# A change to a kernel

A Trainium2 kernel in raw Bass. Each change is traced through the code before it is run; then its result is given, and at the end why.

## The inputs

From the reference program:

~~~python
kernel_name = 'mk_decoder_postln_d1_seqx_r4_7e9924'
~~~

The reference program's inputs, by name, type and shape:

~~~text
x: float32 [4, 1024, 256]
ctx_1024: float32 [4, 77, 256]
L0_attn_w_q: float32 [256, 256]
L0_attn_w_k: float32 [256, 256]
L0_attn_w_v: float32 [256, 256]
L0_attn_w_o: float32 [256, 256]
L0_xattn_Wq: float32 [256, 256]
L0_xattn_bq: float32 [256]
L0_xattn_Wk: float32 [256, 256]
L0_xattn_bk: float32 [256]
L0_xattn_Wv: float32 [256, 256]
L0_xattn_bv: float32 [256]
L0_ffn_gate_w: float32 [256, 8]
L0_ffn_gate_b: float32 [8]
L0_ffn_w1: float32 [8, 256, 1024]
L0_ffn_b1: float32 [8, 1024]
L0_ffn_w2: float32 [8, 1024, 256]
L0_ffn_b2: float32 [8, 256]
~~~

## The kernel

This version passes the check below. Parts that the changes do not touch are left out, as marked.

~~~python
from contextlib import ExitStack
import numpy as np
import concourse.bass as bass
from concourse import mybir
F32, BF16 = mybir.dt.float32, mybir.dt.bfloat16
I32, U32 = mybir.dt.int32, mybir.dt.uint32
ALU, ACT, AX = mybir.AluOpType, mybir.ActivationFunctionType, mybir.AxisListType
P = 128
B, S, D = 4, 1024, 256
C = 77
CP = 96
H, HD = 16, 16
NE, F = 8, 1024
KD = D // P
TB = S // P
NT = B * TB
FT = F // P
NH = B * H
EPS = 1e-5
BETA = D ** -0.5
STACK = 6 * HD
FULL = STACK + 3
ROWS_E = B * S + P
# ... lines 24 to 28 left out
PER = H // KD
# ... lines 30 to 32 left out
class Ticks:
    def __init__(self, sem, per=0, by=1, credit=0):
        self.sem, self.per, self.by, self.credit = sem, per, by, credit
    def value(self, it, k):
        return it * (self.per * self.by) + (k + self.credit) * self.by
    def wait(self, eng, it, k):
# ... lines 39 to 41 left out
        eng.wait_ge(self.sem, v)
def settle(eng, sem):
    eng.sem_inc(sem, 1)
def build_program(nc, x, xT, wqT, wkT, wvT, woT, ctxT, cWqT, cbq, cWk, cbk, cWv, cbv,
                  gate_w, gate_b, w1, b1T, w2, b2, eye, lower, steps, out):
    g = Shared()
    g.x, g.xT, g.wqT, g.wkT, g.wvT, g.woT = x, xT, wqT, wkT, wvT, woT
# ... lines 49 to 53 left out
    with ExitStack() as st:
        def sb(n, s, d=F32): return st.enter_context(nc.sbuf_tensor(n, s, d))
        def sem(n, **kw): return Ticks(st.enter_context(nc.semaphore(n)), **kw)
        g.ident = sb("ident", [P, P])
        g.below = sb("below", [P, P])
        g.ones = sb("ones", [P, P])
        g.step_c = sb("step_c", [P, steps.shape[1]])
        g.run = sb("run", [P, NE])
# ... lines 62 to 78 left out
        at = 0
        for name, n in (("iota8", NE), ("region", NE), ("tiles", FFN_TILES), ("token", NT),
                        ("pads", NE + SPARE), ("anew", NE * (TB + 1))):
            g.col[name] = slice(at, at + n)
            at += n
        stream(nc, g)
def stream(nc, g):
# ... lines 86 to 92 left out
    RING = 4
    HALF = S // 2
    SCALE = float(HD) ** -0.5
    VW = 32
    GROUPS = 8
# ... lines 98 to 111 left out
    GATE = slice(D, D + NE)
    RANK = [slice(D + NE + i * TB * NE, D + NE + (i + 1) * TB * NE) for i in range(2)]
    Q_ROWS, K_ROWS = "lmh", "hml"
# ... lines 115 to 131 left out
    def feeds(p):
        turn, s = divmod(p, TURN)
        return (0, 3).index(s) if turn == TURNS - 1 and s in (0, 3) else None
    def in_pa(n):
        return n >= 2 * (PAIRS - LEAD) + 2
    def group(b, i):
        c, m = (i // 4, i // 2 % 2) if b else (i // 2 % 2, i // 4)
        return c, m, i % 2
    def nth(b, i):
        return (b - 1) * TB + i + 1
    with ExitStack() as st:
        def sb(n, s, d=F32): return st.enter_context(nc.sbuf_tensor(n, s, d))
        def ps(n, s, d=F32): return st.enter_context(nc.psum_tensor(n, s, d))
        def sem(n): return st.enter_context(nc.semaphore(n))
        q_dram = nc.dram_tensor("q_parts", [NH, 3 * HD, S], BF16).ap()
        k_dram = nc.dram_tensor("k_parts", [NH, 3 * HD, S], BF16).ap()
        o_dram = nc.dram_tensor("attention_out", [NH, P, QC], F32).ap()
        m_dram = nc.dram_tensor("minus_maxima", [NH, 32, P], BF16).ap()
        r_dram = nc.dram_tensor("reciprocals", [NH // PER, P, S // HD], F32).ap()
        def room(at, n):
            return g.arena[:, at:at + n]
        qs = [room(1024 * i, 512).bitcast(BF16)[0:FULL, :] for i in range(RING)]
        ks = [room(1024 * i + 512, 512).bitcast(BF16)[0:FULL, :] for i in range(RING)]
        ex_room = room(4096, 4096)
        ex = ex_room.rearrange("p (n s) -> p n s", n=4)
        v_all = room(8192, 4096).rearrange("p (h t d) -> p h t d", h=2 * H, t=TB)
        part = room(12288, 1536).bitcast(BF16).rearrange("p (w a c) -> p w a c", w=2, a=3)
# ... lines 159 to 162 left out
        w_qk = spaces[0][:, :].rearrange("p (w k d) -> p w k d", w=2, k=KD)
# ... lines 164 to 176 left out
        o_sums = [sb(f"o_sums{i}", [P, S // HD]) for i in range(2)]
# ... lines 178 to 181 left out
        x0 = g.flat[:, 0:KD * S].rearrange("p (k s) -> p k s", k=KD)
        late = [ex_room[:, 768 * i:768 * (i + 1)] for i in range(5)] + [o_rep[:, 0:768]]
        first_part = [part[:, i] for i in range(2)] + [ap.bitcast(BF16).rearrange("p (a c) -> p a c", a=3) for ap in late]
        spare_rows = g.flat[:, KD * S:KD * S + SPARE * PAYLOAD].rearrange("p (e w) -> p e w", w=PAYLOAD)
        pad_rows = [g.flat[:, KD * S + at:KD * S + at + PAYLOAD] for at in range(0, NE * (D - 4), D - 4)]
# ... lines 187 to 217 left out
        full = cum
        b2_sb = sb("b2_sb", [P, NE, D])
        xg = [sb(f"xg{i}", [P, PAYLOAD]) for i in range(XS)]
        y_tag = [sb(f"y_tag{i}", [P, 2], I32) for i in range(TAGS)]
        early_room, late_room = xg[2][:, :], x1[:, :, :].rearrange("p i d -> p (i d)")
        xgT = [sb(f"xgT{i}", [P, KD, P]) for i in range(2)]
        w1_e = g.flat[:, 0:KD * F].rearrange("p (k f) -> p k f", k=KD)
        hT = [spaces[i][:, :].rearrange("p (f t) -> p f t", f=FT) for i in range(2)]
        y = [spaces[2][:, i * D:(i + 1) * D] for i in range(2)]
        xr = g.x2_tiles
        c_stats = spaces[2][:, 512:704].rearrange("p (j s) -> p j s", j=NT)
        c_mv = spaces[2][:, 704:768].rearrange("p (j s) -> p j s", j=NT)
        c_dev, c_rstd = (spaces[2][:, 768 + i * NT:768 + (i + 1) * NT] for i in range(2))
        pa = [ps(f"pa{i}", [P, S]) for i in range(2)]
        pb = [ps(f"pb{i}", [P, HALF]) for i in range(2)]
        po = ps("po", [P, HALF])
        px = ps("px", [P, HALF])
        banks = [px, po, pb[0], pb[1]]
        def score_bank(n, half):
            return pa[n % 2][:, half * HALF:(half + 1) * HALF] if in_pa(n) else pb[half][:, :]
        def ex_of(n):
            return spaces[n % 4 * 2][:, :] if n >= MOVED and n % 4 < 2 else ex[:, n % 4]
        def proj_bank(j):
            return (pb[0] if j == MAIN_PROJ else px)[:, 0:D]
# ... lines 242 to 248 stand in the diff
        loaded = [sem(f"loaded{i}") for i in range(RING)]
        neg_stored = [sem(f"neg_stored{i}") for i in range(2)]
        rows_in = [sem(f"rows_in{i}") for i in range(RING)]
        o_stored = [sem(f"o_stored{i}") for i in range(2)]
        o_back, sums_back = ([sem(f"{n}{i}") for i in range(2)] for n in ("o_back", "sums_back"))
        recs_stored, reps_in = sem("recs_stored"), sem("reps_in")
        x1_in = [sem(f"x1_in{i}") for i in range(XR)]
        x2_out = [sem(f"x2_out{i}") for i in range(B)]
        dump_out, spare_in, pads_in = sem("dump_out"), sem("spare_in"), sem("pads_in")
        first_rows, second_rows = ([sem(f"{n}{i}") for i in range(B)] for n in ("first_rows", "second_rows"))
        first_made, first_h, first_rest, first_m, first_l, first_v = (
            sem(f"first_{n}") for n in ("made", "h", "rest", "m", "l", "v"))
        qk_made, v_made, h_done, v_done, rest_done, m_done, l_done = (
            sem(n) for n in ("qk_made", "v_made", "h_done", "v_done", "rest_done", "m_done", "l_done"))
        weights_mm, weights_made = sem("weights_mm"), sem("weights_made")
        a_done, max_done, b_done, e_done, pv_done = (sem(n) for n in ("a_done", "max_done", "b_done", "e_done", "pv_done"))
        v_ready, neg_split, neg_t, o_out = sem("v_ready"), sem("neg_split"), sem("neg_t"), sem("o_out")
        rec_made, scaled = sem("rec_made"), sem("scaled")
        projected, turned_1, scored, p_turned, crossed, turned_2, gated, ranked = (
            sem(n) for n in ("projected", "turned_1", "scored", "p_turned", "crossed", "turned_2", "gated", "ranked"))
        b_copied, soft_done, p_copied, c_copied, gap_exped = (
            sem(n) for n in ("b_copied", "soft_done", "p_copied", "c_copied", "gap_exped"))
        added, stat_1_done, aggr_1_done, norm_1_done = sem("added"), sem("stat_1"), sem("aggr_1"), sem("norm_1")
        cmax_done, crec_done, mixed, stat_2_done, aggr_2_done, norm_2_done = (
            sem(n) for n in ("cmax", "crec", "mixed", "stat_2", "aggr_2", "norm_2"))
        logits_done, top_done, index_done = sem("logits"), sem("top"), sem("index")
        var_1_done, rstd_1_done, var_2_done, rstd_2_done, reweighted = (
            sem(n) for n in ("var_1", "rstd_1", "var_2", "rstd_2", "reweighted"))
        route = sem("route")
        ROUTE = ["top_f", "hot_0", "hot_1", "both", "gap", "count_0", "count", "rank", "base", "run", "pos", "region",
                 "pick_0", "sum_0", "pick_1", "sum_1", "pos_i", "one_plus", "w_first", "w_second", "token", "weight"]
        set_up, spare_set, pads_set, pads_at = sem("set_up"), sem("spare_set"), sem("pads_set"), sem("pads_at")
        table_1, table_2 = sem("table_1"), sem("table_2")
        TABLE = ["full_i", "shift", "tiles", "cum", "past", "expert", "weighted", "before", "row", "rows_128", "row_at",
                 "expert_at", "left_1", "left_2", "early"]
        TABLE_2 = ["full_i", "shift", "tiles", "late", "cum", "step", "step_last", "step_tiles", "past", "expert", "weighted",
                   "before", "row", "row_0", "rows_128", "row_at", "expert_at"]
        turned_x, half_done, up_done, down_done = (sem(n) for n in ("turned_x", "half_done", "up_done", "down_done"))
        x_taken, relu_done = sem("x_taken"), sem("relu_done")
        w1_copied, kept, raw_done, result_done = sem("w1_copied"), sem("kept"), sem("raw"), sem("result")
        xg_in = [sem(f"xg_in{i}") for i in range(XS)]
        y_out = [sem(f"y_out{i}") for i in range(TAGS)]
        b2_in = sem("b2_in")
        settled_pool, settled_act = sem("settled_pool"), sem("settled_act")
        sums_in = [sem(f"sums_in{n}") for n in range(NG)]
        c_stat, c_aggr, c_var, c_rstd_done, c_normed, out_stored = (
# ... lines 295 to 300 stand in the diff
            top_row = X_ROWS - P if which == 0 else NE - 1
            return eng.value_load(g.table[0:1, which, tile:tile + 1], min_val=0, max_val=top_row)
        def wide(ap, tile_last, n):
            return (ap.rearrange("p (o e) -> p o e", o=1) if tile_last else ap.rearrange("p (t o) -> p t o", o=1)
                    ).to_broadcast([P, n, NE])
        def rows_of(dram, n):
            return dram[n * GT * P:(n + 1) * GT * P, :].rearrange("(p t) d -> p t d", t=GT)
        SET_UP = RING + 7
        def routed(b, name):
            return b * len(ROUTE) + ROUTE.index(name) + 1
        def read_by(p):
            s = p % TURN
            j, before = tile_of(p)
            b = next_batch(p)
            if weights_step(p) is not None:
                return weights_made, weights_step(p) + 1
            if feeds(p) is not None:
                return x_taken, feeds(p) + 1
            if s == 0 and b:
                return rest_done, nth(b, p // TURN % TB)
            if s == 1 and before is not None:
                return c_copied, before + 1
            if s == 2 and j is not None:
                if ranks_step(p) is not None:
                    return route, routed(ranks_step(p), "rank")
                return (logits_done, before + 1) if before is not None else (added, j + 1)
            if s == 3 and b:
                return v_done, nth(b, p // TURN % TB)
            if s >= 4 and j is not None:
                return ((b_copied, j + 1), (soft_done, j + 1), (p_copied, j + 1), (mixed, j + 1))[s - 4]
            return None
        with nc.Block() as block:
# ... lines 333 to 353 stand in the diff
                        sp.wait_ge(b_done, 2 * TB * (i - RING + 1))
                        settle(sp, g.settled_dma)
                    if i % PER == 0:
                        for which in range(2):
                            if b == 0:
# ... lines 359 to 370 stand in the diff
                                 neg_turned[i % 2][:, :]).then_inc(neg_stored[i % 2], 16)
                def load_rows(i):
                    sp.wait_ge(neg_stored[i % 2], 16 * (i // 2 + 1))
                    sp.dma_start(qs[i % RING][STACK:FULL, :], m_dram[i, 0:3 * TB].rearrange("(a t) p -> a (t p)", a=3)
                                 ).then_inc(rows_in[i % RING], 16)
                def store_out(i):
                    sp.wait_ge(o_out, i + 1)
                    sp.dma_start(o_dram[i], o_sb[i % 2][:, :]).then_inc(o_stored[i % 2], 16)
                def load_out(i):
                    n, h = divmod(i, PER)
                    b, k = divmod(n, KD)
                    sp.wait_ge(o_stored[i % 2], 16 * (i // 2 + 1))
                    if i == 0:
                        sp.wait_ge(first_made, GROUPS + TB)
                    if i == H:
                        sp.wait_ge(spare_in, 16)
                    if h == 0 and n >= 2:
                        sp.wait_ge(scaled, n - 1)
                    if h == 0 and b >= 2:
                        sp.wait_ge(projected, TB * (b - 1))
                    settle(sp, g.settled_dma)
                    by_dim = o_dram[i].rearrange("(j c) q -> c j q", j=4)
                    sp.dma_start(g.attn_t[HD * h:HD * (h + 1), b % 2, k, :].rearrange("c (j q) -> c j q", j=4), by_dim[0:HD]
                                 ).then_inc(o_back[n % 2], 16)
                    sp.dma_start(o_sums[n % 2][HD * h:HD * (h + 1), :], by_dim[HD].rearrange("j (x q) -> j x q", x=4)
# ... lines 396 to 399 left out
                def load_reps(n):
# ... lines 401 to 404 left out
                    by_head = r_dram[n].rearrange("(h c) q -> h (c q)", h=PER).rearrange("h (o s) -> h o s", o=1)
                    sp.dma_start(o_rep[:, :], by_head.to_broadcast([PER, HD, S])).then_inc(reps_in, 16)
                def load_x(n):
                    b, c = n // 2 + 1, n % 2
                    if n:
                        sp.wait_ge(v_made, 4 * n)
                        settle(sp, g.settled_dma)
                    for k in range(KD):
                        sp.dma_start(xs[:, k, :], g.xT[k * P:(k + 1) * P, b * S + c * HALF:b * S + (c + 1) * HALF]
                                     ).then_inc(x_next, 16)
                def load_x1(j):
                    if j >= XR:
                        sp.wait_ge(mixed, j - XR + 1)
                        settle(sp, g.settled_dma)
                    sp.dma_start(x1[:, j % XR, :], g.x[j * P:(j + 1) * P, :]).then_inc(x1_in[j % XR], 16)
                def store_x2(j):
                    b, t = divmod(j, TB)
                    sp.wait_ge(norm_2_done, j + 1)
                    sp.dma_start(g.x2_dram[j * P:(j + 1) * P, :], pay[b % 2][:, t, 0:D]).then_inc(x2_out[b], 16)
                def load_w1(n):
                    if n == 0:
                        sp.wait_ge(weights_made, WEIGHTS)
                        settle(sp, g.settled_dma)
                    sp.dma_start(g.w1_sb[:, n // KD, n % KD, :], g.w1[n // KD, n % KD * P:(n % KD + 1) * P, :]
                                 ).then_inc(g.w1_in.sem, 16)
                def load_xg(tile):
                    row = number(sp, tile, 0)
                    if tile >= XS:
                        sp.wait_ge(kept, tile - XS + 1)
# ... lines 434 to 452 stand in the diff
                load_rows(0)
                for i in range(NH):
                    turn, late_half = divmod(i, 2)
                    n, s = divmod(i, PER)
                    if i + 3 < NH:
                        load(i + 3)
                    if late_half and turn % 4 == 3 and (c := turn // 4 + 1) < 2 * (B - 1):
                        load_x(c)
                    if i + 1 < NH:
                        store_neg(i + 1)
                    if n and s == 1:
                        spread_recs(n - 1)
                    if i == NH - 1:
                        sp.wait_ge(v_ready, NH)
                        settle(sp, g.settled_dma)
                        load_w2(sp, 5)
                        sp.wait_ge(b_done, 2 * TB * (NH - 2))
                        settle(sp, g.settled_dma)
                        load_w2(sp, 0)
                        sp.wait_ge(pv_done, MOVED // 2 - 1)
                        settle(sp, g.settled_dma)
                        load_w2(sp, 2)
                    if i:
                        store_out(i - 1)
                    if i + 1 < NH:
                        load_rows(i + 1)
                    if n and s == 1:
                        if n == 1:
                            for m in range(KD):
                                for which in range(2):
                                    sp.wait_ge(first_out[m][which], 96)
# ... lines 484 to 486 left out
                    b = i // H + 1
                    if late_half and b < B:
                        store_group(b, turn % TB)
# ... lines 490 to 494 left out
                    if i == 4:
                        sp.wait_ge(spare_set, 2)
                        rows = NE * ROWS_E
                        sp.dma_start(g.xe_dram[rows:rows + SPARE * P, :].rearrange("(k p) d -> p k d", p=P), spare_rows
# ... lines 499 to 504 left out
                    if H <= i < H + g.w1_loads:
                        load_w1(i - H)
                    if i == H + g.w1_loads:
# ... lines 508 to 519 left out
                    if i == 3 * H + 3:
                        for which in range(2):
                            sp.wait_ge(parts_out[which], 48 * 4 * (B - 1))
                        sp.wait_ge(v_ready, 3 * H)
# ... lines 524 to 532 left out
                spread_recs(NH // PER - 1)
                load_reps(NH // PER - 1)
                for tile in range(FFN_TILES):
                    j = NT - TB + tile - SHIFT
                    if 0 < tile < FFN_TILES - XS:
                        if tile + XS == EARLY:
                            sp.wait_ge(table_2, len(TABLE_2))
                            for b in range(2, B):
                                sp.wait_ge(second_rows[b], 16 * TB)
                            sp.wait_ge(pads_in, 16 * NE)
                        load_xg(tile + XS)
                    if MAIN_PROJ < j < NT - 1:
                        load_x1(j + 1)
                    if MAIN_PROJ < j <= NT:
                        store_x2(j - 1)
                    if tile == TB + SHIFT + 3:
                        sp.wait_ge(pads_set, 1)
                        sp.wait_ge(pads_at, 1)
                        for e in range(NE):
                            row = sp.value_load(pad_i[0:1, e:e + 1], min_val=0, max_val=X_ROWS - P)
                            sp.dma_start(g.xe_dram[bass.ds(row, P), :], pad_rows[e]).then_inc(pads_in, 16)
                for i in range(TAGS):
                    sp.wait_ge(y_out[i], 16 * len(range(i, FFN_TILES, TAGS)))
                for n in range(NG):
                    settle(sp, g.settled_dma)
                    sp.dma_start(xr[:, n * GT:(n + 1) * GT, :], rows_of(g.x2_dram, n)).then_inc(sums_in[n], 16)
            @block.gpsimd
            def _(pool):
# ... lines 561 to 566 stand in the diff
                pool.dma_start(c_bk[:, :], g.cbk).then_inc(cross_in, 16)
                pool.dma_start(c_bq[:, :], g.cbq).then_inc(cross_in, 16)
                pool.dma_start(c_bv[:, :], g.cbv.rearrange("(a n) -> a n", a=1)).then_inc(cross_in, 16)
                pool.wait_ge(set_up, SET_UP)
                def values(i):
                    b = i // H
                    if i >= 2:
                        pool.wait_ge(pv_done, HP * (i - 1))
                    if i == 0:
                        pool.wait_ge(first_v, TB)
                    elif i % H == 0:
                        pool.wait_ge(v_done, TB * b)
                    pool.tensor_tensor(vs[i % 2][:, :, 0:HD], v_all[:, i % (2 * H)], one.rearrange("p (t d) -> p t d", t=TB),
                                       ALU.mult).then_inc(v_ready, 1)
                def split(i):
                    pool.wait_ge(max_done, TB * (i + 1))
                    if i >= 2:
                        pool.wait_ge(neg_t, i - 1)
                    parts = [neg_parts[i % 2][:, TB * a:TB * (a + 1)] for a in range(3)]
                    src = neg[i % 2][:, :]
                    pool.tensor_tensor(parts[0], src, one[:, 0:TB], ALU.mult).then_inc(neg_split, 1)
                    pool.wait_ge(neg_split, 4 * i + 1)
                    pool.tensor_tensor(left[:, :], src, parts[0], ALU.subtract).then_inc(neg_split, 1)
                    pool.wait_ge(neg_split, 4 * i + 2)
                    pool.tensor_tensor(parts[1], left[:, :], one[:, 0:TB], ALU.mult).then_inc(neg_split, 1)
                    pool.wait_ge(neg_split, 4 * i + 3)
                    pool.tensor_tensor(parts[2], left[:, :], parts[1], ALU.subtract).then_inc(neg_split, 1)
                def lower_parts(b, i):
                    which = i % 2
                    n = nth(b, i)
                    pool.wait_ge(rest_done, n)
                    pool.tensor_copy(part[:, which, 1, :], rest[:, n % 2, :]).then_inc(m_done, 1)
                    pool.wait_ge(m_done, n)
                    pool.tensor_tensor(part[:, which, 2, :], rest[:, n % 2, :], part[:, which, 1, :], ALU.subtract
                                       ).then_inc(l_done, 1)
                def scale_heads(n):
                    b, k = divmod(n, KD)
                    pool.wait_ge(o_back[n % 2], 16 * PER * (n // 2 + 1))
# ... lines 605 to 644 left out
                for p in range(PAIRS):
# ... lines 646 to 658 left out
                    n, r = divmod(p, HP * PER)
# ... lines 660 to 663 left out
                    if done >= 0 and s in (2, 3, 5, 6):
                        t = 2 * (2, 3, 5, 6).index(s)
# ... lines 666 to 686 left out
                for tile in range(FFN_TILES):
                    j = NT - TB + tile - SHIFT
                    since = tile - SHIFT
                    if tile == 1:
                        scale_heads(NH // PER - 1)
# ... lines 692 to 714 left out
                for n in range(NG):
                    own = slice(n * GT, (n + 1) * GT)
# ... lines 717 to 721 left out
            def _(pe):
                def whole(out, lhsT, rhs, start, stop):
                    return pe.matmul(out, lhsT, rhs, start=start, stop=stop)
                def quarters(out, lhsT, rhs, start, stop):
                    m = lhsT.shape[1]
                    for at in range(0, m, 32):
                        end = min(at + 32, m)
                        mm = pe.matmul(out[at:end], lhsT[:, at:end], rhs, start=start, stop=stop, tile_position=(0, at))
                    return mm
                def project_qk(product, out, x, cols, m, which):
                    for k in range(KD):
                        mm = product(out[:, :], w_qk[:, which, k, m * P:(m + 1) * P], x[:, k, cols], k == 0, k == KD - 1)
                    return mm
                def project_v(product, out, x, at):
                    for k in range(KD):
                        mm = product(out[:, 0:D], x[:, k, at:at + P], w_v[:, k, :], k == 0, k == KD - 1)
                    return mm
                def cross_weights(i):
# ... lines 740 to 751 left out
                    else:
                        b = i - 2 * KD - 1
                        for k in range(KD):
                            whole(px[0:C, 0:D], c_x[:, k, b * C:(b + 1) * C], c_w[:, 2, k, :], k == 0, False)
                        mm = whole(px[0:C, 0:D], g.ones[0:1, 0:C], c_bv[:, :], False, True)
                    mm.then_inc(weights_mm, 1)
                def proj(j):
# ... lines 759 to 762 left out
                    product = quarters if j <= MAIN_PROJ else whole
# ... lines 764 to 771 left out
                def score(j):
                    pe.wait_ge(b_copied, j + 1)
                    cols = slice(j // TB * C, j // TB * C + C)
                    out = px[:, 0:C]
                    product = quarters if j < MAIN_PROJ else whole
                    for k in range(KD):
                        product(out, turned_b[:, k, :], fold[:, k, cols], k == 0, False)
                    product(out, g.ones[:, :], fold_b[:, cols], False, True).then_inc(scored, 1)
# ... lines 780 to 782 left out
                def cross(j):
                    pe.wait_ge(p_copied, j + 1)
                    product = quarters if j < MAIN_PROJ else whole
# ... lines 786 to 793 left out
                def gate(j):
                    pe.wait_ge(c_copied, j + 1)
                    product = quarters if j < MAIN_GATE else whole
# ... lines 797 to 799 left out
                def ranks(b):
                    pe.wait_ge(route, routed(b, "both"))
                    flat = both[:, :, :].rearrange("p t e -> p (t e)")
                    product = quarters if b < B - 2 else whole
                    product(px[:, RANK[0]], g.below[:, :], flat, True, True)
                    product(px[:, RANK[1]], g.ones[:, :], flat, True, True).then_inc(ranked, 1)
# ... lines 806 to 814 left out
                def side(p):
# ... lines 816 to 827 left out
                    elif s == 0:
                        c, m, which = group(b, turn % TB)
                        pe.wait_ge(x_next, 32 * (2 * (b - 1) + c + 1))
                        project_qk(quarters, px, xs, slice(0, HALF), m, which).then_inc(qk_made, 1)
# ... lines 832 to 849 left out
                def score_max(n):
                    i, t = divmod(n, TB)
                    if t == 0:
                        pe.wait_ge(loaded[i % RING], 96 * (i // RING + 1))
                    if n >= 2:
                        pe.wait_ge(max_done, n - 1)
                    for half in range(2):
                        mm = quarters(pa[n % 2][:, half * HALF:(half + 1) * HALF],
                                      qs[i % RING][0:STACK, t * P:(t + 1) * P],
                                      ks[i % RING][0:STACK, half * HALF:(half + 1) * HALF], True, True)
                    mm.then_inc(a_done, 1)
                def score_exp(n, half):
                    i, t = divmod(n, TB)
                    if t == 0 and half == 0:
                        pe.wait_ge(rows_in[i % RING], 16 * (i // RING + 1))
                    if in_pa(n):
                        pe.wait_ge(max_done, NH * TB - 1 + n % 2)
                        pe.wait_ge(e_done, 2 * n - 3 + half)
                    elif n:
                        pe.wait_ge(e_done, 2 * n - 1 + half)
                    quarters(score_bank(n, half), ks[i % RING][:, t * P:(t + 1) * P],
                             qs[i % RING][:, half * HALF:(half + 1) * HALF], True, True).then_inc(b_done, 1)
                def sums(n):
                    i, t = divmod(n, TB)
                    if t == 0:
                        pe.wait_ge(v_ready, i + 1)
                        if i:
                            pe.wait_ge(o_out, i)
                    pe.wait_ge(e_done, 2 * n + 2)
                    for j in range(4):
                        mm = pe.matmul(po[32 * j:32 * j + VW, 0:QC], vs[i % 2][:, t, :],
                                       ex_of(n)[:, j * QC:(j + 1) * QC], start=t == 0, stop=t == TB - 1,
# ... lines 882 to 891 stand in the diff
                        pe.wait_ge(first_rest, i - 3)
                    project_qk(whole, banks[i % 4], x0, slice(c * HALF, (c + 1) * HALF), m, which).then_inc(first_made, 1)
                pe.wait_ge(v_in, 16)
                for t in range(TB):
                    if t < 4:
                        pe.wait_ge(first_rest, t + 5)
                    else:
                        pe.wait_ge(first_v, t - 3)
                    project_v(whole, banks[t % 4], x0, t * P).then_inc(first_made, 1)
                pe.wait_ge(set_up, SET_UP)
                for n in range(2 * LEAD):
                    score_max(n)
                pe.wait_ge(first_v, TB)
                for p in range(PAIRS):
                    score_exp(2 * p, 0)
                    if p:
                        sums(2 * p - 2)
                    score_exp(2 * p, 1)
                    if p:
                        sums(2 * p - 1)
                    score_exp(2 * p + 1, 0)
                    if p + LEAD < PAIRS:
                        score_max(2 * (p + LEAD))
                    score_exp(2 * p + 1, 1)
                    side(p)
# ... lines 917 to 993 left out
            def _(act):
                def first_high(i):
                    act.wait_ge(first_made, i + 1)
                    act.copy(first_part[i][:, 0, :], banks[i % 4][:, :]).then_inc(first_h, 1)
                def first_middle(i):
                    act.wait_ge(first_rest, i + 1)
                    act.copy(first_part[i][:, 1, :], rest[:, i % 2, :]).then_inc(first_m, 1)
                def take_v(out, b, t, signal):
                    act.copy(v_all[:, b % 2 * H:(b % 2 + 1) * H, t, :], out[:, 0:D].rearrange("p (h d) -> p h d", h=H)
                             ).then_inc(signal, 1)
                def exponentials(n):
                    for half in range(2):
# ... lines 1006 to 1008 left out
                        if n == MOVED and half == 0:
                            act.wait_ge(scaled, NH // PER - 1)
                        act.activation(ex_of(n)[:, half * HALF:(half + 1) * HALF], score_bank(n, half), ACT.Exp,
# ... lines 1012 to 1017 left out
                def high_part(b, i):
                    which = i % 2
                    n = nth(b, i)
                    act.wait_ge(qk_made, n)
                    if n > 2:
                        act.wait_ge(parts_out[which], 48 * ((n - 1) // 2))
                    else:
                        act.wait_ge(first_out[0][which], 96)
                    act.copy(part[:, which, 0, :], px[:, :]).then_inc(h_done, 1)
# ... lines 1027 to 1056 left out
                def behind(p):
                    turn, s = divmod(p, TURN)
                    j, before = tile_of(p)
                    b = next_batch(p)
                    n = weights_step(p)
                    if n is not None:
                        if n < KD:
                            act.wait_ge(weights_mm, n + 1)
                            act.activation(c_k[:, n, :], px[:, 0:B * C], ACT.Identity, bias=c_bk[:, n:n + 1]
                                           ).then_inc(weights_made, 1)
                    elif feeds(p) is not None:
                        copy_x(feeds(p))
                    elif s == 0 and b:
                        high_part(b, turn % TB)
                    elif s == 1 and before is not None:
                        copy_2(before)
                    elif s == 3 and b:
                        i = turn % TB
                        act.wait_ge(v_made, nth(b, i))
                        if i == 0 and b >= 2:
                            act.wait_ge(v_ready, H * (b - 1))
                        take_v(px, b, i, v_done)
                    elif s == 4 and j is not None:
                        copy_1(j)
                    elif s == 6 and j is not None:
                        copy_p(j)
                    if s == 5 and j is not None:
                        soft(j)
# ... lines 1085 to 1095 stand in the diff
                for m in range(KD):
                    for which in range(2):
                        act.wait_ge(first_out[m][which], 96)
                for p in range(PAIRS):
                    exponentials(2 * p)
                    if p and p % HP == 0:
                        take_output(p // HP - 1)
                    exponentials(2 * p + 1)
                    behind(p)
                act.wait_ge(b_done, 2 * NH * TB)
                settle(act, settled_act)
                load_w2(act, 1, halves[1])
                take_output(NH - 1)
                settle(act, settled_act)
                load_w2(act, 3)
                def relu(tile):
                    e = number(act, tile, 1)
                    act.wait_ge(up_done, tile + 1)
                    if tile >= 2:
                        act.wait_ge(down_done, tile - 1)
                    for f in range(FT):
                        ins = act.activation(hT[tile % 2][:, f, :], pH[tile % 2][:, f, :], ACT.Relu,
                                             bias=g.b1_sb[:, bass.ds(e * FT + f, 1)])
                    ins.then_inc(relu_done, 1)
                act.wait_ge(table_1, len(TABLE))
# ... lines 1121 to 1149 left out
            def _(dve):
                def first_remainder(i):
                    dve.wait_ge(first_h, i + 1)
                    if i >= 2:
                        dve.wait_ge(first_l, i - 1)
                    dve.tensor_tensor(rest[:, i % 2, :], banks[i % 4][:, :], first_part[i][:, 0, :], ALU.subtract
                                      ).then_inc(first_rest, 1)
                def first_low(i):
                    dve.wait_ge(first_m, i + 1)
                    dve.tensor_tensor(first_part[i][:, 2, :], rest[:, i % 2, :], first_part[i][:, 1, :], ALU.subtract
                                      ).then_inc(first_l, 1)
                def remainder(b, i):
                    which = i % 2
                    n = nth(b, i)
                    dve.wait_ge(h_done, n)
                    if n > 2:
                        dve.wait_ge(l_done, n - 2)
                    dve.tensor_tensor(rest[:, n % 2, :], px[:, :], part[:, which, 0, :], ALU.subtract).then_inc(rest_done, 1)
# ... lines 1168 to 1187 left out
                def reciprocals(n):
                    dve.wait_ge(sums_back[n % 2], 16 * PER * (n // 2 + 1))
# ... lines 1190 to 1286 left out
                def rows(b):
# ... lines 1288 to 1311 left out
                def tabled_1(name):
                    return TABLE.index(name) + 1
                def tabled_2(name):
                    return TABLE_2.index(name) + 1
                def early_tiles(stage):
# ... lines 1317 to 1320 left out
                    if stage == 0:
# ... lines 1322 to 1329 left out
                        dve.tensor_tensor_scan(cum[:, :], g.ones[:, 0:NE], tiles[:, :], 0.0, ALU.mult, ALU.add).then_inc(table_1, 1)
# ... lines 1331 to 1354 left out
                def late_tiles(stage):
# ... lines 1356 to 1359 left out
                    if stage == 0:
# ... lines 1361 to 1370 left out
                        dve.tensor_tensor_scan(cum[:, :], g.ones[:, 0:NE], tiles[:, :], 0.0, ALU.mult, ALU.add).then_inc(table_2, 1)
# ... lines 1372 to 1402 left out
                def side_taken(p):
# ... lines 1404 to 1438 left out
                    if s == 6:
# ... lines 1440 to 1443 left out
                        if done >= 0 and since == 1:
                            rows(done)
# ... lines 1446 to 1448 left out
                    if turn == TURNS - 3 and s in (1, 4, 5, 6):
                        early_tiles((1, 4, 5, 6).index(s))
                def copy_w1(tile, k, e):
                    if tile:
                        dve.wait_ge((half_done, up_done)[k], tile)
                    dve.tensor_copy(w1_e[:, k], g.w1_sb[:, bass.ds(e, 1), k].rearrange("p e f -> p (e f)")).then_inc(w1_copied, 1)
                dve.memset(g.ones[:, :], 1.0).then_inc(set_up, 1)
                for i in range(2):
                    dve.memset(vs[i][:, :, HD:VW], 1.0).then_inc(set_up, 1)
                    dve.memset(neg_parts[i][:, :], 0.0).then_inc(set_up, 1)
                for i in range(RING):
                    dve.memset(ks[i][STACK:FULL, :], 1.0).then_inc(set_up, 1)
                dve.memset(g.run[:, :], 0.0)
                dve.memset(pr[:, C:CP], 0.0)
                dve.memset(fold_b[:, :], 0.0)
                dve.memset(cv[64:CP, :, :], 0.0).then_inc(g.settled, 1)
                dve.memset(g.neg_half[:, :], -0.5).then_inc(set_up, 1)
                dve.memset(eps[:, :], EPS).then_inc(set_up, 1)
                for i in range(GROUPS):
                    first_remainder(i)
                    if i:
                        first_low(i - 1)
                first_low(GROUPS - 1)
                for i in range(2):
                    dve.memset(pay[i][:, :, D:PAYLOAD], 0.0)
# ... lines 1474 to 1480 stand in the diff
                        maxima(2 * (p + LEAD))
                    if p == PAIRS - 1:
                        g.w1_in.wait(dve, 0, g.w1_loads)
                        e = number(dve, 0, 1)
                        dve.wait_ge(projected, MAIN_PROJ + 1)
                        for k in range(KD):
                            copy_w1(0, k, e)
                    side_taken(p)
                    if p + LEAD < PAIRS:
                        maxima(2 * (p + LEAD) + 1)
                    i, s = divmod(p, HP)
                    if s == 0 and i + 1 < NH:
                        turn_neg(i + 1)
                    n, s = divmod(p, HP * PER)
                    if n and s == HP + 1:
                        reciprocals(n - 1)
                    if p == 8:
                        dve.wait_ge(const_in, 16 * CONSTANTS)
                        dve.wait_ge(spare_set, 1)
                        dve.tensor_copy(spare_rows[:, :, D].bitcast(I32), g.step_c[:, g.col["pads"]][:, NE:NE + SPARE]
                                        ).then_inc(spare_set, 1)
                def keep(tile):
                    dve.wait_ge(xg_in[tile % XS], 16 * (tile // XS + 1))
                    if tile >= TAGS:
                        dve.wait_ge(y_out[tile % TAGS], 16 * (tile // TAGS))
# ... lines 1506 to 1526 left out
                reciprocals(NH // PER - 1)
                dve.wait_ge(b2_in, 16)
                for tile in range(FFN_TILES):
# ... lines 1530 to 1557 left out
                    if tile == 1:
                        dve.wait_ge(scaled, NH // PER)
                        result(0)
                    if tile == SHIFT + 1:
                        positions(B - 2)
                        rows(B - 2)
# ... lines 1564 to 1577 left out
                    if tile == TB + SHIFT + 1:
                        counts(B - 1)
                        positions(B - 1)
                        rows(B - 1)
# ... lines 1582 to 1603 left out
def kernel(**inputs):
# ... lines 1605 to 1617 left out
    arrays = {
        "x": lay(a["x"].reshape(B * S, D)),
        "xT": lay(a["x"].reshape(B * S, D).T),
        "wqT": lay(a["L0_attn_w_q"].T), "wkT": lay(a["L0_attn_w_k"].T),
# ... lines 1622 to 1630 left out
        "eye": np.eye(P, dtype=f32), "lower": np.triu(np.ones((P, P), f32), 1), "steps": steps,
# ... lines 1632 to 1639 left out
~~~

## The check

Each version is built for the chip and then run in the instruction-level simulator with its race detector on. The run must end, and the outputs must be finite and agree with the reference within bounds. A version can fail by a data race, a semaphore race, a deadlock, NaN or inf, wrong values, a read of memory that it has not written, or a refusal by the build. The simulator fills memory that was never written with NaN and refuses most reads of bytes that still belong to an earlier tile. The race detector takes semaphore waits and drains, with what follows from them, as order. Queue order serves between TensorE's matmuls and transposes, except in the row-tile case below; on another engine it does not order a compute instruction's write after an earlier compute instruction's read, whatever the distance. It also counts as data races, when nothing orders them, two engines on one PSUM bank and 32-partition quadrant, reads included; two matmuls from different row tiles of one tiling mode into one bank and quadrant; and two Pool instructions in which different Q7 cores both read or both write the same 16 partitions, the cores being counted from each operand's start partition. A wait on an engine's compute instruction covers its earlier compute instructions. Most reads of SBUF or PSUM bytes last written under another tensor's name are refused, padding included.

## Change 1, to the kernel above

~~~diff
--- before.py
+++ after.py
@@ -242,7 +242,7 @@
         pH = [pa[i][:, :].rearrange("p (f t) -> p f t", f=FT) for i in range(2)]
         pX = [bank[:, 0:D].rearrange("p (k t) -> p k t", k=KD) for bank in (px, px, po)]
         pY = [pb[i][:, 0:D] for i in range(2)]
-        w_in, v_in, x_in, x_next = sem("w_in"), sem("v_in"), [sem(f"x_in{c}") for c in range(2)], sem("x_next")
+        w_in, v_in, x_in, x_next = [sem(f"w_in_{n}") for n in "qk"], sem("v_in"), [sem(f"x_in{c}") for c in range(2)], sem("x_next")
         const_in, cross_in = sem("const_in"), sem("cross_in")
         first_out = [[sem(f"first_out_{n}{m}") for n in "qk"] for m in range(KD)]
         parts_out = [sem(f"parts_out_{n}") for n in "qk"]
@@ -295,6 +295,31 @@
             sem(n) for n in ("c_stat", "c_aggr", "c_var", "c_rstd", "c_normed", "out_stored"))
         def load_w2(eng, e, f=slice(0, FT)):
             eng.dma_start(g.w2_sb[:, e, f], g.w2[e].rearrange("(f p) d -> p f d", p=P)[:, f]).then_inc(g.w2_in.sem, 16)
+        def store_parts(eng, b, i, source, landed):
+            c, m, which = group(b, i)
+            dram, rows = ((q_dram, Q_ROWS), (k_dram, K_ROWS))[which]
+            head = b * H + m * PER
+            for r, name in enumerate(rows):
+                eng.dma_start(dram[head:head + PER, HD * r:HD * (r + 1), c * HALF:(c + 1) * HALF],
+                              source[:, "hml".index(name), :]).then_inc(landed, 16)
+        def store_first(eng, i):
+            c, m, which = group(0, i)
+            eng.wait_ge(first_l, i + 1)
+            store_parts(eng, 0, i, first_part[i], first_out[m][which])
+        def load_parts(eng, i, which):
+            at = 0
+            for n in (3, 2, 1):
+                rows = slice(at, at + HD * n)
+                if which == 0:
+                    eng.dma_start(qs[i % RING][rows, :], q_dram[i, HD * (3 - n):3 * HD]).then_inc(loaded[i % RING], 16)
+                else:
+                    eng.dma_start(ks[i % RING][rows, :], k_dram[i, 0:HD * n]).then_inc(loaded[i % RING], 16)
+                at += HD * n
+        def load_first_x(eng, c, k):
+            eng.dma_start(x0[:, k, c * HALF:(c + 1) * HALF], g.xT[k * P:(k + 1) * P, c * HALF:(c + 1) * HALF]
+                          ).then_inc(x_in[c], 16)
+        def load_w_qk(eng, which):
+            eng.dma_start(w_qk[:, which], (g.wqT, g.wkT)[which].rearrange("(k p) n -> p k n", p=P)).then_inc(w_in[which], 16)
         W2_LOADS = NE + 1
         halves = [slice(i * FT // 2, (i + 1) * FT // 2) for i in range(2)]
         def number(eng, tile, which):
@@ -333,21 +358,12 @@
             @block.sync
             def _(sp):
                 def store_group(b, i):
-                    c, m, which = group(b, i)
-                    dram, rows = ((q_dram, Q_ROWS), (k_dram, K_ROWS))[which]
-                    if b == 0:
-                        sp.wait_ge(first_l, i + 1)
-                        source, landed = first_part[i], first_out[m][which]
-                    else:
-                        n = nth(b, i)
-                        sp.wait_ge(l_done, n)
-                        if n > 2:
-                            sp.wait_ge(parts_out[which], 48 * ((n - 1) // 2))
-                        source, landed = part[:, which], parts_out[which]
-                    head = b * H + m * PER
-                    for r, name in enumerate(rows):
-                        sp.dma_start(dram[head:head + PER, HD * r:HD * (r + 1), c * HALF:(c + 1) * HALF],
-                                     source[:, "hml".index(name), :]).then_inc(landed, 16)
+                    n = nth(b, i)
+                    which = i % 2
+                    sp.wait_ge(l_done, n)
+                    if n > 2:
+                        sp.wait_ge(parts_out[which], 48 * ((n - 1) // 2))
+                    store_parts(sp, b, i, part[:, which], parts_out[which])
                 def load(i):
                     b, m = divmod(i // PER, KD)
                     if i >= RING:
@@ -359,12 +375,8 @@
                                 sp.wait_ge(first_out[m][which], 96)
                             else:
                                 sp.wait_ge(parts_out[which], 48 * (4 * (b - 1) + 3 + m))
-                    at = 0
-                    for n in (3, 2, 1):
-                        rows = slice(at, at + HD * n)
-                        sp.dma_start(qs[i % RING][rows, :], q_dram[i, HD * (3 - n):3 * HD]).then_inc(loaded[i % RING], 16)
-                        sp.dma_start(ks[i % RING][rows, :], k_dram[i, 0:HD * n]).then_inc(loaded[i % RING], 16)
-                        at += HD * n
+                    for which in range(2):
+                        load_parts(sp, i, which)
                 def store_neg(i):
                     sp.wait_ge(neg_t, i + 1)
                     sp.dma_start(m_dram[i].rearrange("c (q r) -> q c r", q=4),
@@ -434,19 +446,18 @@
                         sp.wait_ge(turned_x, tile - XS + 1)
                         settle(sp, g.settled_dma)
                     sp.dma_start(xg[tile % XS][:, :], g.xe_dram[bass.ds(row, P), :]).then_inc(xg_in[tile % XS], 16)
-                for which, w in enumerate((g.wqT, g.wkT)):
-                    sp.dma_start(w_qk[:, which], w.rearrange("(k p) n -> p k n", p=P)).then_inc(w_in, 16)
+                load_w_qk(sp, 0)
                 for c in range(2):
-                    for k in range(KD):
-                        sp.dma_start(x0[:, k, c * HALF:(c + 1) * HALF], g.xT[k * P:(k + 1) * P, c * HALF:(c + 1) * HALF]
-                                     ).then_inc(x_in[c], 16)
+                    load_first_x(sp, c, 0)
                 sp.dma_start(w_v[:, :, :], g.wvT.rearrange("(k p) n -> p k n", p=P)).then_inc(v_in, 16)
-                for i in range(4):
-                    store_group(0, i)
-                load(0)
-                load(1)
-                for i in range(4, GROUPS):
-                    store_group(0, i)
+                for i in range(0, 4, 2):
+                    store_first(sp, i)
+                sp.wait_ge(first_out[0][0], 96)
+                for i in range(2):
+                    load_parts(sp, i, 0)
+                for i in range(4, GROUPS, 2):
+                    store_first(sp, i)
+                sp.wait_ge(first_out[0][1], 96)
                 load(2)
                 load_x(0)
                 store_neg(0)
@@ -561,6 +572,8 @@
                 one = g.ones[:, :]
                 for c in range(2):
                     pool.wait_ge(x_in[c], 16 * KD)
+                for i in range(1, GROUPS, 2):
+                    store_first(pool, i)
                 pool.dma_start(c_x[:, :, :], g.ctxT.rearrange("(k p) n -> p k n", p=P)).then_inc(cross_in, 16)
                 for i, w in enumerate((g.cWk, g.cWqT, g.cWv)):
                     pool.dma_start(c_w[:, i], w.rearrange("(k p) n -> p k n", p=P)).then_inc(cross_in, 16)
@@ -882,10 +895,14 @@
                                        tile_position=(0, 32 * j))
                     if n % 2:
                         mm.then_inc(pv_done, 1)
-                pe.wait_ge(w_in, 32)
+                pe.wait_ge(set_up, 1)
+                for _ in range(26):
+                    whole(banks[1][:, 0:P], g.ones[:, :], g.ones[:, :], True, True)
                 pe.wait_ge(x_in[0], 16 * KD)
                 for i in range(GROUPS):
                     c, m, which = group(0, i)
+                    if i < 2:
+                        pe.wait_ge(w_in[which], 16)
                     if i == 2:
                         pe.wait_ge(x_in[1], 16 * KD)
                     if i >= 4:
@@ -1085,11 +1102,17 @@
                     done, since = divmod(turn - DELAY, TB)
                     if s == 7 and since == 0 and done >= 1:
                         gap_exp(done - 1)
+                load_first_x(act, 0, 1)
+                load_w_qk(act, 1)
+                load_first_x(act, 1, 1)
                 for i in range(GROUPS):
                     first_high(i)
                     if i:
                         first_middle(i - 1)
                 first_middle(GROUPS - 1)
+                act.wait_ge(first_out[0][1], 96)
+                for i in range(2):
+                    load_parts(act, i, 1)
                 for t in range(TB):
                     act.wait_ge(first_made, GROUPS + t + 1)
                     take_v(banks[t % 4], 0, t, first_v)
@@ -1474,7 +1497,7 @@
                 dve.memset(spare_rows, 0.0).then_inc(spare_set, 1)
                 for n in range(2 * LEAD):
                     maxima(n)
-                    if n == TB + 2:
+                    if n == TB:
                         turn_neg(0)
                 for p in range(PAIRS):
                     if p + LEAD < PAIRS:
~~~

### Trace

1. The hunks in order.
- `w_in` becomes two semaphores, `w_in_q` and `w_in_k`.
- New helpers: `store_parts`, `store_first`, `load_parts`, `load_first_x`, `load_w_qk`.
- `store_group` on sync keeps only batches 1 and up (`part`, `parts_out`).
- `load` issues three q loads, then three k loads (`qs`, `ks`, `loaded`).
- The sync prologue keeps the q weights, x0 for k=0, the even first groups and the q rows of heads 0 and 1.
- The pool stores the odd first groups into `k_dram` (`first_out[m][1]`).
- The PE waits on `set_up` 1, runs 26 matmuls into `banks[1]` (`po`) and splits its weight wait.
- ACT loads x0 for k=1, the k weights and the k rows of heads 0 and 1.
- `turn_neg(0)` moves from n == TB+2 = 10 to n == TB = 8.

2. Input loads. `load_first_x(sp, c, 0)` and `load_first_x(act, c, 1)` each add 16 to `x_in[c]`. Both the PE and the pool wait for `16 * KD` = 32, the full total, so no partial mix of the two queues can meet the wait. The slices `x0[:, 0, ...]` and `x0[:, 1, ...]` are disjoint, and so are the `w_qk[:, 0]` and `w_qk[:, 1]` blocks. The ACT DMAs are issued before any ACT wait, so no cycle starts there.

3. Weight waits. `group(0, i)` gives i=0 → (c0, m0, q), i=1 → (c0, m0, k), i=2 → (c1, m0, q), i=7 → (c1, m1, k). `if i < 2: pe.wait_ge(w_in[which], 16)` covers q before group 0 and k before group 1. Later groups come after both waits on the same engine. Each semaphore has one DMA of 16. Closed.

4. Warm-up matmuls. Is `g.ones` written? `dve.memset(g.ones[:, :], 1.0).then_inc(set_up, 1)` is the first DVE instruction, so value 1 belongs to it. The increments printed are 1 + 4 + 4 + 2 = 11 = RING + 7, all from DVE, which per the Trainium skill's PSUM page is a strict FIFO with updates on completion. A later DVE increment therefore cannot meet the wait first. Operands are fp32 [128,128], and the output is 128 columns of one bank, 512 bytes.

5. Does anything else use `po` then? The first reader of `banks[1]` is `first_high(1)`, which waits `first_made` 2. That increment is on the group 1 projection, issued after all 26. Group 1 starts with `k == 0` as start=True, so the ones products are overwritten. Both use `whole`, the full array, so no row-tile pair arises, and the skill's PSUM page has matmul writes landing in issue order. Closed.

6. First stores. Sync takes i = 0, 2, 4, 6 and the pool takes 1, 3, 5, 7. Each waits `first_l` at i+1. `first_out[0][0]` gets groups 0 and 2, 3 × 16 × 2 = 96; `first_out[0][1]` gets 1 and 3 from the pool, 96; the m=1 pair gets 4, 6 and 5, 7. Every wait is for the full 96. The pool stores bf16 SBUF to bf16 DRAM with no cast, 512 contiguous elements per row, which is legal for a software-generated DMA. The source is not PSUM.

7. Loads of heads 0 and 1. Sync waits `first_out[0][0]` at 96 and reads `q_dram` heads 0 and 1. ACT waits `first_out[0][1]` at 96 and reads `k_dram`. PER is 8, so both heads are in m=0, covering all 1024 columns through c=0 and c=1. Row counts are 48+32+16 = 96 = STACK. `loaded[0]` receives 48 from each queue, and the PE waits for 96. The next increments on `loaded[0]` come from `load(4)`, after `b_done` 16, which lies behind the PE's own wait for 96. No early mixing is possible.

8. `load(2)` and `load(3)` have no `first_out` wait inside `load`, since i % 8 is not 0. Does an unguarded k read result? `sp.wait_ge(first_out[0][1], 96)` precedes `load(2)` and sync already waited for the q side. Heads 3 to 7 follow on the same sequencer. `load(8)` waits `first_out[1][0..1]`. Closed. The ones rows 96 to 98 of `ks` are other partitions than the loads write.

9. Lost waits. Sync formerly met `first_l` 8 through group 7; now its highest is 7 before `load_x(0)`. Does anything after it rely on group 7? `load_x(0)` writes `xs`, whose definition is left out. The old code did not wait for group 7's store to land, nor for all the `x0` or `w_v` reads, so `xs` could not share with `first_part[7]` or those. Only bytes last used by the group 7 split itself could matter: `rest`, whose reads are also part of later work, is separately named. The printed lines show no such sharing.

10. Reuse of first parts. `part[:, 0]` and `part[:, 1]` are overwritten by `high_part`, after `first_out[0][which]` at 96, and also after ACT's loop over all four semaphores, which stands before the exponentials. That loop also guards `ex_room` (first parts 2 to 6). `o_rep` holds first part 7; the sync branch at n == 1 waits all four `first_out` at 96. The pool's stores are covered because completion is taken from the semaphores, not the queue.

11. Does the prologue deadlock? ACT finishes all highs and middles before waiting `first_out[0][1]`. The pool's group 3 store needs `first_l` 4: DVE has `first_remainder(4)` before `first_low(3)`, needing `first_h` 5; the PE's group 4 needs only `first_rest` 1. All these come from work ACT does before its wait. The pool first waits `x_in` 32, fed by unconditional DMAs. ACT then takes v tiles; PE tiles 4 to 7 wait `first_v`, now later but reachable. The pool waits `first_l` up to 8, needing nothing from the cross loads that follow. `values(0)` needs `first_v` 8, reachable too.

12. `store_group(b, i)` for b ≥ 1: `group` returns which = i % 2, the value now computed directly. `store_parts` recomputes c, m and head. For b=1, i=2: n=3, wait `parts_out[0]` 48, as before. Removing the b=0 branch drops only the waits now in `store_first`.

13. `turn_neg(0)` at n == 8. Its body is left out, but its input comes from `split(0)`, which waits `max_done` TB = 8. `maxima(7)` has already delivered the eighth. The pool's path to `split(0)` depends on `first_v` and `set_up`, neither of which needs DVE maxima. Can the PE block it? The PE has issued `score_max` tiles subject to `loaded` at 96 on each head's first tile and to `max_done` n-1, and it raises `first_made` before those tiles. Columns of head 1 go to `neg[1]`, not the `neg[0]` that split reads. `neg_t` order is unchanged. If the pool's hidden lines waited for more than 9 maxima a cycle could appear, but nothing printed does so.

14. Semaphore budget: one more name is allocated. The printed lists sum to roughly 150 against the 256 on the core, of which some are reserved. The names `w_in_q` and `w_in_k` are distinct from the printed ones.

15. Weighing: no fault follows from the printed lines. The riskiest new access is the k load on ACT of rows stored by the pool, closed by `act.wait_ge(first_out[0][1], 96)`, with `sp.wait_ge(first_out[0][1], 96)` doing the same for `load(2)`. What remains is the hidden bodies around `turn_neg` and the placement of `xs`. The forecast is a pass.

Verdict before the run: it passes the check (chance of passing: 87 in 100).

### Result

The version passed the check. It also gave the right result on a Trainium2 chip.

## Why change 1 passed

A near version failed with a data race:

~~~text
RaceCondition: Single-core race (core 0)
READ(k_parts) without proper synchronization with prior op WRITE(k_parts) that updates first_out_k0 to 16, but this READ only waited on first_out_k0 >= 0. Both are SDMA packets (numbered per (queue, engine) ring, over the whole run, in the order their producers registered them): prior is packets on SWDGE queue 0 (qPoolDynamic) engines 0,1,2,3,4,5,6,7 (#0 on engine 0); current is packets on HWDGE queue of SP (qSPDynamicHW) engines 0,1,2,3,4,5,6,7,8,9,10,11,12,13,14,15 (#25 on engine 0): different DMA queues, and nothing but a waited semaphore orders packets across queues. Remedy: wait the earli [cut]
[cut]
~~~

From that version to this one:

~~~diff
--- before.py
+++ after.py
@@ -458,4 +458,5 @@
                 for i in range(4, GROUPS, 2):
                     store_first(sp, i)
+                sp.wait_ge(first_out[0][1], 96)
                 load(2)
                 load_x(0)
~~~

The place most easily broken is the k side of the first heads. The pool now issues the odd first groups with `store_first(pool, i)`, while sync issues `load(2)`, which reads `k_dram`. Inside `load`, the `first_out` waits stand under `if i % PER == 0`, so `load(2)` has none of its own. `sp.wait_ge(first_out[0][1], 96)` before it supplies the order. Groups 1 and 3 make three stores of 16 each, so 96 is the full total.

The near version lacks only that line. Its message names a read of `k_parts` on the SP queue against a pool write that raises `first_out_k0` to 16, waited only to 0. The message does not print the line. The reading is likely the first k load of `load(2)`: sync issues 22 DMAs before it (4 inputs, 12 stores, 6 q loads), then 3 q loads, so the first k load is number 25 from zero, matching `#25` if each DMA registers one packet on engine 0.

The deciding rule is in the message: nothing but a waited semaphore orders packets across queues. The Trainium skill's DMA page agrees. In the kernel before the change, sync waited for both `first_out` semaphores in `load(0)`, so `load(2)` was covered. ACT's k loads have their own wait for 96.

The trace in hindsight. The forecast was right. Step 8 decided it: it asked whether `load(2)` reads k rows unguarded and closed on the sync wait for `first_out[0][1]`, the very line whose absence broke the near version. Step 7 closed the matching ACT read. Step 9 rested on the left-out definition of `xs`, step 13 on the left-out body of `turn_neg`, and step 14 on a rough count with left-out list lengths. The pass settles these doubts for the checker, and the chip run gave the right result. Step 9 could have closed more tightly: DVE issues `first_remainder(7)` before `first_low(6)`, so `first_l` at 7 already means that the group 7 projection is done.

To carry over. When DMA stores move to another engine's queue, look at every later load of that DRAM tensor, including those whose waits sit in a conditional branch run only for some indices. Check that the issuing engine has waited for the full count of the stores' semaphore, itself or through another engine's wait that it is ordered behind.
